# A change to a kernel

A Trainium2 kernel in Tile for eight cores. Each change is traced through the code before it is run; then its result is given, and at the end why.

## The inputs

From the reference program:

~~~python
kernel_name = 'mk_seq_preln_d2_jaxref_r8_88e21c'
~~~

The reference program's inputs, by name, type and shape, before any split over the cores:

~~~text
L0_attn_x: bfloat16 [16, 256, 128]
L0_attn_W1: bfloat16 [128, 128]
L0_attn_b1: bfloat16 [128]
L0_attn_W2: bfloat16 [128, 16]
L0_attn_b2: bfloat16 [16]
L0_attn_W3: bfloat16 [128, 16]
L0_attn_b3: bfloat16 [16]
L0_attn_A: bfloat16 [128, 16]
L0_ffn_Wr: bfloat16 [128, 9]
L0_ffn_Wg: bfloat16 [9, 128, 352]
L0_ffn_Wu: bfloat16 [9, 128, 352]
L0_ffn_Wd: bfloat16 [9, 352, 128]
L1_attn_Wk: bfloat16 [128, 128]
L1_attn_Wq: bfloat16 [128, 128]
L1_attn_Wv: bfloat16 [128, 128]
L1_attn_Wu: bfloat16 [128, 128]
L1_attn_kln_w: bfloat16 [8]
L1_attn_kln_b: bfloat16 [8]
L1_attn_qln_w: bfloat16 [8]
L1_attn_qln_b: bfloat16 [8]
L1_ffn_centroids: bfloat16 [64, 128]
L1_ffn_expert_biases: bfloat16 [64]
L1_ffn_Ws_up: bfloat16 [128, 64]
L1_ffn_Ws_down: bfloat16 [64, 128]
L1_ffn_W_up: bfloat16 [64, 128, 64]
L1_ffn_W_down: bfloat16 [64, 64, 128]
~~~

## The kernel

This version passes the check below. Parts that the changes do not touch are left out, as marked.

~~~python
import contextlib
import numpy as np
import concourse.bass as bass
import concourse.tile as tile
from concourse import mybir
BF = mybir.dt.bfloat16
F32 = mybir.dt.float32
ACT = mybir.ActivationFunctionType
ALU = mybir.AluOpType
AX = mybir.AxisListType
P = 128
H = 128
E0, I0 = 9, 352
NI = E0 * I0
E1, F1 = 64, 64
HEADS, S = 16, 8
EPS = 1e-5
NSEL = (8, 0)
BIAS = {"t": 100, "a0": 47.5, "a1": 40, "r0": 51.5, "s0": 31.7, "r1": 16.7, "s1": 15.7, "f0": 16.9, "su": 4.2, "q0": 20.7, "f1": -7.3, "g1": 10.6, "q1": 24.4, "e0": 12.1, "o0": 29.6, "e1": 25.5, "o1": 27.0, "u0": 19.0, "d0": 16.6, "u1": 14.2, "d1": -12.4}
CFG = {'g1': 14, 'q1': 3, 'r0': 3, 'u0': 0, 'last': 4, 'ev': (), 'pm': (), 'fa': (), 'dx': (4, 0), 'za': (0, 1), 'xa': ()}
SAFE = 75.0
def input_shard_spec():
    return {"L0_attn_x": (("core_a", "core_b", "hbm"), None, None)}
def kernel(tc, ins, outs):
    nc = tc.nc
    out = outs[0]
    with contextlib.ExitStack() as es:
        cp = es.enter_context(tc.tile_pool(name="const", bufs=1))
        rp = es.enter_context(tc.tile_pool(name="ring", bufs=1))
        banks = [es.enter_context(tc.tile_pool(name=f"ps{k}", bufs=1, space=bass.MemoryType.PSUM)) for k in range(8)]
        plan = Plan(nc, tc, cp, banks, {"A": 1, "B": 2, "C": 3, "M": 8, "S": 4}, {"sg": 31, "hd": 6, "cwb": 4})
        plan.rp = rp
        Kern(tc, ins, out, cp, plan).run()
def make_consts():
    p = np.arange(P)
    ident = np.eye(P, dtype=np.float32)
    cm = ident - (p[:, None] // S == p[None, :] // S) / float(S)
    rep = np.zeros((P, P), np.float32)
    rep[:S] = (p[None, :] % S) == np.arange(S)[:, None]
    cen = ident - 1.0 / P
    bf = np.concatenate([ident, cen, cm, rep], 1)
    m4 = ((p[:, None] // S) % 4 == np.arange(4)[None, :]).astype(np.float32)
    f32 = np.concatenate([ident, np.full((P, 64), -0.5, np.float32), m4], 1).astype(np.float32)
    e, j, m = np.arange(P)[:, None, None], np.arange(max(NSEL))[None, :, None], np.arange(P)[None, None, :]
    sel = (e == 2 * j + m // F1).astype(np.float32).reshape(P, -1)
    as_bf = lambda a: (np.ascontiguousarray(a, np.float32).view(np.uint32) >> 16).astype(np.uint16)
    return {"bf": as_bf(bf), "f32": f32, "sel": as_bf(sel)}
def _np_shape(shape, idx):
    if not isinstance(idx, tuple):
        idx = (idx,)
    out, box = [], []
    for d, n in enumerate(shape):
        k = idx[d] if d < len(idx) else slice(None)
        if isinstance(k, slice):
            r = range(*k.indices(n))
            out.append(len(r))
            box.append((r[0], r[-1] + 1))
        else:
            box.append((k, k + 1))
    return tuple(out), tuple(box)
def _rearranged(shape, pattern, sizes):
# ... lines 62 to 75 left out
    size = dict(sizes)
    for g, n in zip(lhs, shape):
        known = int(np.prod([size[a] for a in g if a in size] or [1]))
        for a in g:
            if a not in size:
                size[a] = n // known
    return tuple(int(np.prod([size[a] for a in g])) for g in rhs)
class View:
    def __init__(self, buf, chain, shape, box, dt):
        self.buf, self.chain, self.shape, self.box, self.dt = buf, chain, shape, box, dt
    def _with(self, step, shape, box=None):
        return View(self.buf, self.chain + [step], shape, self.box if box is None else box, self.dt)
    def __getitem__(self, idx):
        shape, box = _np_shape(self.shape, idx)
        return self._with(("__getitem__", (idx,), {}), shape, box if not self.chain else None)
    def rearrange(self, pattern, **kw):
        return self._with(("rearrange", (pattern,), kw), _rearranged(self.shape, pattern, kw))
    def unsqueeze(self, d):
        return self._with(("unsqueeze", (d,), {}), self.shape[:d] + (1,) + self.shape[d:])
    def to_broadcast(self, shape):
        return self._with(("to_broadcast", (shape,), {}), tuple(shape))
    def real(self):
        ap = self.buf.tile
        for m, a, k in self.chain:
            ap = getattr(ap, m)(*a, **k)
        return ap
class Buf:
    def __init__(self, shape, dt, name, space, tile=None):
        self.shape, self.dt, self.name, self.space, self.tile = tuple(shape), dt, name, space, tile
        self.writes, self.reads, self.users, self.ready = [], [], [], 0.0
        self.slot = None
    def __getitem__(self, idx):
        return View(self, [], self.shape, tuple((0, n) for n in self.shape), self.dt)[idx]
class Op:
    __slots__ = ("eng", "obj", "method", "args", "kw", "dur", "succ", "npred", "ready", "rank", "bias", "allocs",
                 "start", "end", "i", "stage", "np0", "rd0", "views", "ins", "cols", "small", "low")
class Engine:
    def __init__(self, plan, eng, obj):
        self._plan, self._eng, self._obj = plan, eng, obj
    def __getattr__(self, method):
        return lambda *a, **k: self._plan.record(self._eng, self._obj, method, a, k)
class Plan:
    HOP = {"PE": 0.2, "ACT": 0.18, "DVE": 0.17, "POOL": 0.15, "SP": 0.0}
    OWN = {"PE": 0.0, "ACT": 0.06, "DVE": 0.06, "POOL": 0.1, "SP": 0.0}
    def __init__(self, nc, tc, cp, banks, caps, rings):
        self.nc, self.tc, self.cp, self.banks, self.caps, self.rings = nc, tc, cp, banks, caps, rings
        self.ops, self.stage, self.arena = [], "a0", None
        self.vector, self.scalar, self.gpsimd = Engine(self, "DVE", nc.vector), Engine(self, "ACT", nc.scalar), Engine(self, "POOL", nc.gpsimd)
        self.tensor, self.sync = Engine(self, "PE", nc.tensor), Engine(self, "SP", nc.sync)
        self.n = 0
    def buf(self, shape, dt, name, space="sb"):
        self.n += 1
        return Buf(shape, dt, f"{name}_{self.n}", space)
    def edge(self, a, b, hop=0.0):
        if a is not b:
            a.succ.append((b, hop))
            b.npred += 1
    def record(self, eng, obj, method, args, kw):
# ... lines 134 to 140 left out
        op.views = w + r
        hit = lambda x, y: all(a < d and c < b for (a, b), (c, d) in zip(x, y))
        preds = {}
        for v in r:
# ... lines 145 to 167 left out
    def cost(self, op, w, r):
        eng, m, kw = op.eng, op.method, op.kw
        free = lambda v: int(np.prod(v.shape[1:]))
        op.cols = 0
        op.small = 0
# ... lines 173 to 198 left out
    def run(self):
# ... lines 200 to 235 left out
        ready = [op for op in ops if op.npred == 0]
        tick, cols, warm, t_small = 0, 0.0, False, None
        order = []
        while ready:
            best = None
            slot_of = {}
            for op in ready:
                t = max(free[op.eng], op.ready)
                ok, sl = True, []
                for b in op.allocs:
                    pool = ring[b.space[5:]] if b.space.startswith("ring:") else bank
                    if pool is bank:
                        held = sum(1 for x in bank if x[1] is not None and x[1].space == b.space)
                        if held >= self.caps[b.space]:
                            ok = False
                            break
                    c = [(x[0], k) for k, x in enumerate(pool) if x[1] is None and k not in [q for p_, q in sl if p_ is pool]]
                    if not c:
                        ok = False
                        break
                    tf, k = min(c)
# ... lines 257 to 286 left out
            end = op.end + (2.4 if eng == "SP" else 0.0)
            for b, (pool, k) in zip(op.allocs, sl):
                pool[k][1] = b
                b.slot = (pool is bank, k)
# ... lines 291 to 306 left out
    def issue(self):
        ET = mybir.EngineType
        with self.tc.manual_schedule(engines={ET.PE, ET.Activation, ET.DVE, ET.Pool}):
            for op in self.order:
                for v in op.views:
                    b = v.buf
                    if b.tile is None:
                        if b.space == "sb" and self.arena:
                            b.tile = self.arena.take(b)
                        elif b.space == "sb":
                            b.tile = self.cp.tile(list(b.shape), b.dt, name=b.name)
                        elif b.slot[0]:
                            b.tile = self.banks[b.slot[1]].tile(list(b.shape), b.dt, name=f"bank{b.slot[1]}")
                        else:
                            b.tile = self.rp.tile(list(b.shape), b.dt, name=f"{b.space[5:]}{b.slot[1]}")
                f = lambda v: v.real() if isinstance(v, View) else v
                op.ins = getattr(op.obj, op.method)(*[f(a) for a in op.args], **{k: f(v) for k, v in op.kw.items()})
class Arena:
    def __init__(self, tiles):
        self.tiles, self.k, self.at = tiles, 0, 0
    def take(self, b):
        n = int(np.prod(b.shape[1:])) * (2 if b.dt == F32 else 1)
        if self.at + n > self.tiles[self.k].shape[1]:
            self.k, self.at = self.k + 1, 0
        ap = self.tiles[self.k][0:b.shape[0], self.at:self.at + n]
        self.at += n + n % 2
        if b.dt == F32:
            ap = ap.bitcast(F32)
        if len(b.shape) > 2:
            names = "abcd"[:len(b.shape) - 1]
            ap = ap.rearrange("p (%s) -> p %s" % (" ".join(names), " ".join(names)), **dict(zip(names, b.shape[1:])))
        return ap
class Pool:
    def __init__(self, plan, space):
        self.plan, self.space = plan, space
    def tile(self, shape, dt, name="t", bufs=None):
        space = "ring:" + name if name in self.plan.rings else self.space
        return self.plan.buf(shape, dt, name, space)
class Kern:
    def __init__(self, tc, ins, out, cp, plan):
        self.tc, self.rnc, self.ins, self.out, self.cp = tc, tc.nc, ins, out, cp
        self.nc = self.plan = plan
        self.wp = Pool(plan, "sb")
        self.psA, self.psB, self.psC, self.psM, self.psS = (Pool(plan, k) for k in "ABCMS")
        self.dma_q, self.dma_t, self.dma_done = 0.72, 1.0, []
    def const(self, shape, dt, name):
        return Buf(shape, dt, name, "sb", self.cp.tile(shape, dt, name=name))
    def dma(self, q, out, src, slow=False):
        (self.rnc.sync if q == "sy" else self.rnc.scalar).dma_start(out=out.real(), in_=src)
        size = int(np.prod(out.shape)) * (4 if out.dt == F32 else 2)
        self.dma_q = max(self.dma_q + 0.36, self.dma_done[-8] + 0.7 if len(self.dma_done) >= 8 else 0.0)
        self.dma_t = max(self.dma_t, self.dma_q) + size / 334e3 * (2 if slow else 1)
        out.buf.ready = self.dma_t + 0.95
        self.dma_done.append(out.buf.ready)
    def load(self, q, shape, src, name, dt=BF, slow=False):
        t = self.const(shape, dt, name)
        self.dma(q, t[:], src, slow)
        return t
    def setup(self):
        nc, ins = self.rnc, self.ins
        sy, sc, ga = "sy", "sc", self.plan.gpsimd
        x = ins["L0_attn_x"]
        consts = make_consts()
        cb = nc.inline_tensor(consts["bf"], name="kc_bf")
        cf = nc.inline_tensor(consts["f32"], name="kc_f32")
        csel = nc.inline_tensor(consts["sel"], name="kc_sel")
        cbt = self.const([P, 256], BF, "cb")
        cbt2 = self.const([P, 256], BF, "cb2")
        cbv = cb[:, :].bitcast(BF)
        wc = (self.const([P, 128], BF, "w1"), self.const([P, 32], BF, "w23"))
        self.wrn = self.const([P, E0], BF, "wrn")
        bb = self.const([P, 128], BF, "b1")
        self.cb2 = self.const([2, 160], BF, "csb")
        b1 = ins["L0_attn_b1"][:].partition_broadcast(P)
        xb = self.const([P, 2, 2, H], BF, "xb")
        self.xb = [xb[:, b] for b in range(2)]
        self.dma("sy", xb[:], x.rearrange("b (p i) d -> p b i d", i=2))
        self.dma("sc", cbt[:], cbv[:, 0:256])
        self.dma("sy", wc[0][:], ins["L0_attn_W1"][:, :])
        self.rnc.scalar.preload_act_table(ACT.Softplus)
        self.dma("sc", bb[:], b1)
        self.dma("sy", wc[1][:, 0:16], ins["L0_attn_W2"][:, :])
        self.dma("sc", wc[1][:, 16:32], ins["L0_attn_W3"][:, :])
        for q, k, c in (("sy", "2", slice(128, 144)), ("sc", "3", slice(144, 160)), ("sy", "1", slice(0, 128))):
            self.dma(q, self.cb2[1:2, c], ins["L0_attn_b" + k][:].unsqueeze(0))
        self.dma("sy", self.wrn[:], ins["L0_ffn_Wr"][:, :])
        cft = self.load(sc, [P, cf.shape[1]], cf[:, :], "cf", F32)
        self.wc, self.bb = wc, bb
        self.idf = cft[:, 0:128]
        msk = cft[:, 192:196]
        self.ident = cbt[:, 0:128]
        self.cen = cbt[:, 128:256]
        cm = cbt2[:, 0:128]
        rep = cbt2[0:8, 128:256]
        self.neghalf = self.const([P, 2], F32, "neghalf")
        ga.memset(self.neghalf[:], -0.5)
        self.neg1 = self.const([P, P], BF, "neg1")
        ga.memset(self.neg1[:], -1.0)
        self.eps = self.const([P, 1], F32, "eps")
        ga.memset(self.eps[:], EPS)
        self.one = self.const([P, 1], F32, "one")
        ga.memset(self.one[:], 1.0)
        self.wg = self.load(sy, [P, E0, I0], ins["L0_ffn_Wg"].rearrange("e h i -> h e i"), "wg")
        self.wu = self.load(sy, [P, E0, I0], ins["L0_ffn_Wu"].rearrange("e h i -> h e i"), "wu")
        wd_src = ins["L0_ffn_Wd"].rearrange("e i h -> i e h")
        self.wd = self.const([P, E0, 3, H], BF, "wd")
        for c in range(3):
            r = min(128, I0 - 128 * c)
            self.dma("sy", self.wd[0:r, :, c, :], wd_src[128 * c:128 * c + r])
        self.dma("sy", cbt2[:], cbv[:, 256:512])
        nat = {}
        for n in ("Wq", "Wk", "Wv", "Wu"):
            nat[n] = self.load(sy, [P, P], ins["L1_attn_" + n][:, :], "nat" + n)
        w8 = self.const([S, 4], BF, "lnwb8")
        for i, n in enumerate(("qln_w", "qln_b", "kln_w", "kln_b")):
            self.dma("sy", w8[:, i:i + 1], ins["L1_attn_" + n][:].unsqueeze(1))
        cent_nat = self.load(sy, [E1, P], ins["L1_ffn_centroids"][:, :], "cent_nat")
        self.ebias = self.const([P, E1], BF, "ebias")
        self.dma("sy", self.ebias[:], ins["L1_ffn_expert_biases"][:].partition_broadcast(P))
        self.sel = self.load(sy, [P, max(NSEL), P], csel[:, :].bitcast(BF).rearrange("e (j m) -> e j m", m=P), "sel")
        self.wsu = self.load(sy, [P, F1], ins["L1_ffn_Ws_up"][:, :], "wsu")
        self.wsd = self.load(sy, [F1, H], ins["L1_ffn_Ws_down"][:, :], "wsd")
        self.wup = self.load(sy, [P, E1, F1], ins["L1_ffn_W_up"].rearrange("e d f -> d e f"), "wup", slow=True)
        self.wdn = self.load(sy, [P, E1 // 2, H], ins["L1_ffn_W_down"].rearrange("(j e) f d -> (e f) j d", e=2), "wdn",
                             slow=True)
        self.lw = self.const([1, 4, S], BF, "lnwb_row")
        for i, n in enumerate(("qln_w", "qln_b", "kln_w", "kln_b")):
            self.dma("sy", self.lw[:, i, :], ins["L1_attn_" + n][:].unsqueeze(0))
        self.nat, self.cm, self.rep, self.w8, self.msk, self.cent_nat = nat, cm, rep, w8, msk, cent_nat
        self.vext = []
        for b in range(2):
            v = self.const([P, 2, HEADS, S + 1], BF, f"vext{b}")
            ga.memset(v[:], 1.0)
            self.vext.append(v)
    def setup2(self):
        nc, nat, cm = self.nc, self.nat, self.cm
        self.wqkv = self.const([P, 384], BF, "wqkv")
        ps = self.psM.tile([P, 512], F32, name="M")
        nc.tensor.matmul(ps[:, 0:128], lhsT=nat["Wq"][:], rhs=cm, start=True, stop=True)
        nc.tensor.matmul(ps[:, 128:256], lhsT=nat["Wk"][:], rhs=cm, start=True, stop=True)
        nc.tensor.matmul(ps[:, 256:384], lhsT=nat["Wv"][:], rhs=self.ident, start=True, stop=True)
        nc.tensor.matmul(ps[:, 384:512], lhsT=nat["Wu"][:], rhs=self.ident, start=True, stop=True)
        nc.scalar.activation(out=self.wqkv[:], in_=ps[:, 0:384], func=ACT.Copy)
        self.wut = self.const([P, 128], BF, "wut")
        nc.scalar.activation(out=self.wut[:], in_=ps[:, 384:512], func=ACT.Copy)
        ps2 = self.psM.tile([P, 512], F32, name="M")
        nc.tensor.matmul(ps2[:, 128:192], lhsT=self.cent_nat[:], rhs=self.ident[0:64, 0:64], start=True, stop=True)
        cT = self.const([P, E1], BF, "centT")
        nc.scalar.activation(out=cT[:], in_=ps2[:, 128:192], func=ACT.Copy)
        nc.tensor.matmul(ps2[:, 0:64], lhsT=self.cen, rhs=cT[:], start=True, stop=True)
        nc.tensor.matmul(ps2[:, 64:68], lhsT=self.rep, rhs=self.w8[:], start=True, stop=True)
        self.cent = self.const([P, E1], F32, "cent")
        nc.scalar.activation(out=self.cent[:], in_=ps2[:, 0:64], func=ACT.Copy)
        self.wbf = self.const([P, 4], F32, "lnwb")
        nc.vector.tensor_copy(self.wbf[:], ps2[:, 64:68])
        self.qwb = self.const([P, 2], F32, "qwb")
        nc.vector.tensor_scalar(out=self.qwb[:], in0=self.wbf[:, 0:2], scalar1=self.wbf[:, 2:3], scalar2=None, op0=ALU.mult)
    def rsqrt(self, ss, shape, scale, ph):
        nc, wp = self.nc, self.wp
        v = wp.tile(shape, F32, name="rq_v")
        y = wp.tile(shape, F32, name="rq_y")
        self.tab(nc.scalar.activation(out=v[:], in_=ss[:], func=ACT.Ln, scale=scale, bias=self.eps[:, 0:1]), ph)
        self.tab(nc.scalar.activation(out=y[:], in_=v[:], func=ACT.Exp, scale=-0.5), ph)
        return y
    def tab(self, op, phase):
        self.phases.setdefault(phase, []).append(op)
    def tables(self):
        prev = []
        for k, ops in sorted(self.phases.items()):
            if k > 1:
                a = self.nc.scalar
                ld = a.preload_act_table_set("natural_log_exp_and_others") if k % 2 else a.preload_act_table(ACT.Silu)
                for op in prev:
                    self.after(ld, op)
                for op in ops:
                    self.after(op, ld)
            prev = ops
    def after(self, a, b):
        if a is not None and b is not None:
            self.plan.edge(b, a)
    def evac(self, on_act, out, in_):
        self.nev = getattr(self, "nev", -1) + 1
        if on_act != (self.nev in CFG["ev"]):
            return self.nc.scalar.activation(out=out, in_=in_, func=ACT.Copy)
        return self.nc.vector.tensor_copy(out, in_)
    def stats(self, xf, behind=None):
        nc, wp = self.nc, self.wp
        st = wp.tile([P, 2, 6], F32, name="st")
        mv = wp.tile([P, 2, 2], F32, name="mv")
# ... lines 496 to 499 left out
        rs = wp.tile([P, 2], F32, name="rs")
        ve = wp.tile([P, 2], F32, name="ve")
        self.mk["ve"] = nc.vector.tensor_scalar(out=ve[:], in0=mv[:, :, 1], scalar1=EPS, scalar2=None, op0=ALU.add)
        nc.gpsimd.tensor_tensor(out=rs[:], in0=ve[:], in1=self.neghalf[:, 0:2], op=ALU.pow)
        self.mk['var'] = ve
        return mv, rs
    def transpose(self, xf, f32, on_act, natural=False, behind=None):
        nc, wp = self.nc, self.wp
        dt = F32 if f32 else BF
        pt = self.psM.tile([P, 2, H], dt, name="M")
        for i in range(2):
            self.mk["T"] = nc.tensor.transpose(pt[:, i, :], xf[:, i, :], self.idf if f32 else self.ident)
            self.after(self.mk["T"], behind)
        xT = wp.tile([H, 2, P], dt, name="xTf" if f32 else "xTb", bufs=2 if f32 else 4)
        o = xT[:].rearrange("h i p -> h (i p)").rearrange("h (p i) -> h i p", i=2) if natural else xT[:]
        self.evac(on_act, o, pt[:])
        return xT
    def normalize(self, xf, mv, rs, behind=None):
        xn = self.wp.tile([P, 2, H], BF, name="xnb")
        self.nn = getattr(self, "nn", -1) + 1
        if self.nn in CFG["xa"]:
            nm = self.wp.tile([P, 2], F32, name="nm")
            nr = self.wp.tile([P, 2], F32, name="nr")
            self.nc.gpsimd.tensor_scalar(out=nm[:], in0=mv[:, :, 0], scalar1=-1.0, scalar2=None, op0=ALU.mult)
            self.nc.gpsimd.tensor_tensor(out=nr[:], in0=nm[:], in1=rs[:], op=ALU.mult)
            for i in range(2):
                self.mk["xn"] = self.nc.scalar.activation(out=xn[:, i, :], in_=xf[:, i, :], func=ACT.Identity,
                                                          scale=rs[:, i:i + 1], bias=nr[:, i:i + 1])
            return xn
        for i in range(2):
            self.mk["xn"] = self.nc.vector.tensor_scalar(
                out=xn[:, i, :], in0=xf[:, i, :], scalar1=mv[:, i, 0:1], scalar2=rs[:, i:i + 1],
                op0=ALU.subtract, op1=ALU.mult)
            self.after(self.mk["xn"], behind)
        return xn
    def setup1(self):
        nc = self.nc
        pw = self.psM.tile([P, 160], F32, name="M")
        for w, c in zip(self.wc, (slice(0, 128), slice(128, 160))):
            nc.tensor.matmul(pw[:, c], lhsT=self.neg1[:], rhs=w[:], start=True, stop=True)
            if c.start == 0:
                self.ncs = self.const([P, 128], F32, "ncs")
                nc.scalar.activation(out=self.ncs[:], in_=pw[:, c], func=ACT.Copy)
            nc.scalar.activation(out=self.cb2[0:1, c], in_=pw[0:1, c], func=ACT.Copy)
    def setup1b(self):
        nc = self.nc
        pw = self.psM.tile([P, E0], F32, name="M")
        nc.tensor.matmul(pw[:], lhsT=self.cen, rhs=self.wrn[:], start=True, stop=True)
        self.wr = self.const([P, E0], F32, "wr")
        nc.scalar.activation(out=self.wr[:], in_=pw[:], func=ACT.Copy)
    def l0_attn_a(self, b):
        x = self.xb[b]
        return self.transpose(x, False, True), self.stats(x), self.mk["var"]
    def l0_attn(self, b, xT, mr, ve):
        nc, wp = self.nc, self.wp
        x = self.xb[b]
        mv, rs = mr
        ms = wp.tile([P, 2, 2], BF, name="ms")
        nc.gpsimd.tensor_copy(ms[:, :, 0], mv[:, :, 0])
        nc.gpsimd.tensor_tensor(out=ms[:, :, 1], in0=ve[:], in1=rs[:], op=ALU.mult)
        pm = self.psM.tile([2, 2, P], BF, name="M")
        for i in range(2):
            nc.tensor.transpose(pm[:, i, :], ms[:, i, :], self.ident)
        mr = wp.tile([2, 2, P], BF, name="mr")
        nc.scalar.activation(out=mr[:], in_=pm[:], func=ACT.Copy)
        dl = wp.tile([P, 2, H], F32, name="dl")
        ps = self.psA.tile([P, 2, 128], F32, name="A")
        for i in range(2):
            nc.tensor.matmul(ps[:, i, :], lhsT=xT[:, i, :], rhs=self.wc[0][:], start=True, stop=not CFG["za"][b])
            if CFG["za"][b]:
                nc.tensor.matmul(ps[:, i, :], lhsT=mr[:, i, :], rhs=self.cb2[:, 0:128], start=False, stop=True)
        if CFG["za"][b]:
            for i in range(2):
                self.tab(nc.scalar.activation(out=dl[:, i], in_=ps[:, i, :], func=ACT.Softplus, scale=rs[:, i:i + 1]), 1)
        else:
            zc = wp.tile([P, 2, 128], F32, name="zc")
            z = wp.tile([P, 2, 128], F32, name="z")
            for i in range(2):
                nc.vector.scalar_tensor_tensor(out=zc[:, i, :], in0=self.ncs[:], scalar=mv[:, i, 0:1], in1=ps[:, i, :],
                                               op0=ALU.mult, op1=ALU.add)
            for i in range(2):
                nc.vector.scalar_tensor_tensor(out=z[:, i, :], in0=zc[:, i, :], scalar=rs[:, i:i + 1], in1=self.bb[:],
                                               op0=ALU.mult, op1=ALU.add)
            for i in range(2):
                self.tab(nc.scalar.activation(out=dl[:, i], in_=z[:, i, :], func=ACT.Softplus), 1)
        r2 = wp.tile([P, 2], F32, name="r2")
        r3 = wp.tile([P, 2], F32, name="r3")
        nc.gpsimd.tensor_tensor(out=r2[:], in0=rs[:], in1=rs[:], op=ALU.mult)
        nc.gpsimd.tensor_tensor(out=r3[:], in0=r2[:], in1=rs[:], op=ALU.mult)
        pb = self.psA.tile([P, 2, 32], F32, name="A")
        for i in range(2):
            nc.tensor.matmul(pb[:, i, :], lhsT=xT[:, i, :], rhs=self.wc[1][:], start=True, stop=False)
            nc.tensor.matmul(pb[:, i, :], lhsT=mr[:, i, :], rhs=self.cb2[:, 128:160], start=False, stop=True)
        bc = wp.tile([P, 2, 32], F32, name="bc")
        nc.scalar.activation(out=bc[:], in_=pb[:], func=ACT.Copy)
        pr = wp.tile([P, 2, 16], F32, name="pr")
        rss = wp.tile([P, 2], F32, name="rss")
        for i in range(2):
            nc.vector.scalar_tensor_tensor(out=pr[:, i, :], in0=bc[:, i, 0:16], scalar=r3[:, i:i + 1], in1=bc[:, i, 16:32],
                                           op0=ALU.mult, op1=ALU.mult, accum_out=rss[:, i:i + 1])
        return mv, rss, dl
    def l0_attn_c(self, b, mv, rss, dl, behind=None):
        nc, wp = self.nc, self.wp
        x = self.xb[b]
        u = wp.tile([P, 2, H], F32, name="u")
        x1 = wp.tile([P, 2, H], F32, name="x1")
        for i in range(2):
            ui = nc.vector.scalar_tensor_tensor(out=u[:, i, :], in0=x[:, i, :], scalar=mv[:, i, 0:1], in1=dl[:, i, :],
# ... lines 608 to 613 left out
    def l0_route(self, b, x1, m=None):
        nc, wp = self.nc, self.wp
# ... lines 616 to 619 left out
        pr = self.psM.tile([P, 2, E0], F32, name="M")
        for i in range(2):
            nc.tensor.matmul(pr[:, i, :], lhsT=xr[:, i, :], rhs=self.wr[:], start=True, stop=True)
        xn = self.normalize(x1, mv, rs, m.get("cw"))
        xT = self.transpose(xn, False, True)
        m2["xn"], m2["T"] = self.mk["xn"], self.mk["T"]
        lg = wp.tile([P, 2, E0], F32, name="lg")
        for i in range(2):
            nc.vector.tensor_scalar(out=lg[:, i, :], in0=pr[:, i, :], scalar1=rs[:, i:i + 1], scalar2=None, op0=ALU.mult)
        m8 = wp.tile([P, 2, 8], F32, name="m8")
        for i in range(2):
            nc.vector.max(out=m8[:, i, :], in_=lg[:, i, :])
        av = wp.tile([P, 2], F32, name="av")
        nc.vector.tensor_reduce(out=av[:], in_=m8[:, :, 0:2], axis=AX.X, op=ALU.add)
        d = wp.tile([P, 2, E0], F32, name="d")
        nc.vector.scalar_tensor_tensor(out=d[:], in0=av[:].unsqueeze(2).to_broadcast([P, 2, E0]), scalar=-0.5,
                                       in1=lg[:], op0=ALU.mult, op1=ALU.add)
        th = wp.tile([P, 2, E0], F32, name="th")
        self.tab(nc.scalar.activation(out=th[:], in_=d[:], func=ACT.Tanh), 2)
        msk = wp.tile([P, 2, E0], F32, name="msk")
        for i in range(2):
            nc.vector.tensor_scalar(out=msk[:, i, :], in0=lg[:, i, :], scalar1=m8[:, i, 1:2], scalar2=0.5,
                                    op0=ALU.is_ge, op1=ALU.mult)
        cw = wp.tile([P, 2, E0], BF, name="cw0")
        m2["cw"] = nc.vector.scalar_tensor_tensor(out=cw[:], in0=th[:], scalar=1.0, in1=msk[:], op0=ALU.add, op1=ALU.mult)
        return (xn, xT, cw), m2
    def l0_scale(self, b, xn, xT, cw):
        nc, wp = self.nc, self.wp
        xs = wp.tile([H, E0, 2, P], BF, name="xs")
        yield xs
        d0 = CFG["dx"][b]
        dg = self.p0[b]
        for e0 in range(d0, E0, 4):
            n = min(4, E0 - e0)
            for i in range(2):
                nc.gpsimd.tensor_tensor(out=dg[:, e0 // 4, 0:n, i, :], in0=self.ident.unsqueeze(1).to_broadcast([P, n, P]),
                                        in1=cw[:, i, e0:e0 + n].unsqueeze(2).to_broadcast([P, n, P]), op=ALU.mult)
        if b == 1:
            yield
        for e0 in range(0, E0, 2):
            n = min(2, E0 - e0)
            pb = (self.psM if b else self.psB).tile([P, 2, 2, P], F32, name="M" if b else "B")
            if e0 >= d0:
                for i in range(2):
                    nc.tensor.matmul(pb[:, 0:n, i, :], lhsT=xn[:, i, :], rhs=dg[:, e0 // 4, e0 % 4:e0 % 4 + n, i, :],
                                     start=True, stop=True)
                nc.scalar.activation(out=xs[:, e0:e0 + n], in_=pb[:, 0:n], func=ACT.Copy)
            else:
                for e in range(n):
                    for i in range(2):
                        nc.tensor.matmul(pb[:, e, i, :], lhsT=cw[:, i, e0 + e:e0 + e + 1].to_broadcast([P, P]),
                                         rhs=self.ident, start=True, stop=True)
                nc.vector.tensor_tensor(out=xs[:, e0:e0 + n], in0=pb[:, 0:n],
                                        in1=xT[:].unsqueeze(1).to_broadcast([H, n, 2, P]), op=ALU.mult)
            yield
    def l0_ffn(self, b, x1, xT, xs, scale=None):
        nc, wp = self.nc, self.wp
        xTf = xT[:].rearrange("h i t -> h (i t)")
        acc = self.psC.tile([P, 2, H], F32, name="C")
# ... lines 679 to 682 left out
        for gi, grp in enumerate(groups):
# ... lines 684 to 686 left out
            pg = self.psA.tile([P, 2, 256], F32, name="A")
            pu = self.psB.tile([P, 2, 256], F32, name="B")
            sg = wp.tile([P, 2, 256], BF, name="sg", bufs=32)
            hd = wp.tile([P, 2, 256], BF, name="hd", bufs=6)
            stage = self.plan.stage
            self.plan.stage = "g1" if b else "f0"
            for k, (e, c, _) in enumerate(grp):
                nc.tensor.matmul(pg[0:r, k, :], lhsT=self.wg[:, e, c * 128:c * 128 + r], rhs=xTf, start=True, stop=True)
            sl = nc.scalar.activation(out=sg[0:r, 0:n, :], in_=pg[0:r, 0:n, :], func=ACT.Silu)
            self.tab(sl, 4 if b and gi >= CFG["g1"] else 2)
            self.plan.stage = stage
            for k, (e, c, _) in enumerate(grp):
                nc.tensor.matmul(pu[0:r, k, :], lhsT=self.wu[:, e, c * 128:c * 128 + r],
                                 rhs=xs[:, e].rearrange("h i t -> h (i t)"), start=True, stop=True)
            if (b, gi) in CFG["fa"]:
                ub = wp.tile([P, 2, 256], BF, name="sg")
                nc.scalar.activation(out=ub[0:r, 0:n, :], in_=pu[0:r, 0:n, :], func=ACT.Copy)
                pu = ub
            nc.vector.tensor_tensor(out=hd[0:r, 0:n, :], in0=pu[0:r, 0:n, :], in1=sg[0:r, 0:n, :], op=ALU.mult)
            for k, (e, c, _) in enumerate(grp):
                for i in range(2):
                    last = grp is groups[-1] and k == n - 1 and i == 1
                    nc.tensor.matmul(acc[:, i, :], lhsT=hd[0:r, k, i * 128:(i + 1) * 128], rhs=self.wd[0:r, e, c, :],
                                     start=first, stop=last)
                    first = False
        x2 = wp.tile([P, 2, H], F32, name="x2")
        nc.vector.tensor_tensor(out=x2[:], in0=x1[:], in1=acc[:], op=ALU.add)
        return x2
    def l1_qk(self, b, x2):
        nc, wp = self.nc, self.wp
        act = b == 0
        xn = self.normalize(x2, *self.stats(x2))
        xT = self.transpose(xn, False, act, natural=True)
        ps = self.psM.tile([P, 2, 256], F32, name="M")
        pv = self.psM.tile([P, 2, 128], F32, name="M")
        for i in range(2):
            nc.tensor.matmul(ps[:, i, :], lhsT=xT[:, i, :], rhs=self.wqkv[:, 0:256], start=True, stop=True)
        for i in range(2):
            nc.tensor.matmul(pv[:, i, :], lhsT=xT[:, i, :], rhs=self.wqkv[:, 256:384], start=True, stop=True)
        vx = self.vext[b]
        self.evac(act, vx[:, :, :, 0:S], pv[:].rearrange("p i (h s) -> p i h s", s=S))
        sq = wp.tile([P, 2, 256], BF, name="sq")
        nc.scalar.activation(out=sq[:], in_=ps[:], func=ACT.Square)
        ss = wp.tile([P, 2, 32], F32, name="ss")
        nc.vector.tensor_reduce(out=ss[:], in_=sq[:].rearrange("p i (h s) -> p i h s", s=S), axis=AX.X, op=ALU.add)
        rs = self.rsqrt(ss, [P, 2, 32], 1.0 / S, CFG["q1"] if b else 3)
        qk = wp.tile([P, 2, 32, S], BF, name="qk")
        nc.vector.tensor_tensor(out=qk[:], in0=ps[:].rearrange("p i (h s) -> p i h s", s=S),
                                in1=rs[:].unsqueeze(3).to_broadcast([P, 2, 32, S]), op=ALU.mult)
        pt = self.psM.tile([P, 2, 2, P], BF, name="M")
        for i in range(2):
            for w in range(2):
                nc.tensor.transpose(pt[:, w, i, :], qk[:, i, w * 16:(w + 1) * 16, :].rearrange("p h s -> p (h s)"),
                                    self.ident)
        kT = wp.tile([P, 2, P], BF, name="kT")
        self.evac(act, kT[:], pt[:, 1])
        qT = wp.tile([P, 2, P], BF, name="qT")
        nc.vector.tensor_scalar(out=qT[:], in0=pt[:, 0], scalar1=self.qwb[:, 0:1], scalar2=self.qwb[:, 1:2],
                                op0=ALU.mult, op1=ALU.add)
        qm = wp.tile([P, 4, 2, P], BF, name="qm")
        for j in range(4):
            nc.vector.tensor_scalar(out=qm[:, j], in0=qT[:], scalar1=self.msk[:, j:j + 1], scalar2=None, op0=ALU.mult)
        return kT, qm
    def safe_flag(self):
        nc, wp = self.nc, self.wp
        pw = wp.tile([1, 2, S], F32, name="g_pw")
        nc.vector.tensor_tensor(out=pw[:], in0=self.lw[:, 0:2, :], in1=self.lw[:, 2:3, :].to_broadcast([1, 2, S]), op=ALU.mult)
        p2 = wp.tile([1, 2, S], F32, name="g_p2")
        nc.vector.tensor_tensor(out=p2[:], in0=pw[:], in1=pw[:], op=ALU.mult)
        nb = wp.tile([1, 2], F32, name="g_nb")
        nc.vector.tensor_reduce(out=nb[:, 0:1], in_=p2[:, 0, :], axis=AX.X, op=ALU.max)
        nc.vector.tensor_reduce(out=nb[:, 1:2], in_=p2[:, 1, :], axis=AX.X, op=ALU.add)
        nc.vector.tensor_scalar(out=nb[:, 0:1], in0=nb[:, 0:1], scalar1=float(S), scalar2=None, op0=ALU.mult)
        half = wp.tile([1, 2], F32, name="g_half")
        nc.gpsimd.memset(half[:], 0.5)
        rt = wp.tile([1, 2], F32, name="g_rt")
        nc.gpsimd.tensor_tensor(out=rt[:], in0=nb[:], in1=half[:], op=ALU.pow)
        bd = wp.tile([1, 1], F32, name="g_bd")
        nc.vector.tensor_tensor(out=bd[:], in0=rt[:, 0:1], in1=rt[:, 1:2], op=ALU.add)
        fl = wp.tile([1, 1], mybir.dt.int32, name="g_fl")
        nc.vector.tensor_scalar(out=fl[:], in0=bd[:], scalar1=SAFE, scalar2=None, op0=ALU.is_lt)
        return fl
    def shifted_scores(self, b, kT, qm, p0, p1):
        nc, wp = self.nc, self.wp
        sc = 1.0 / float(np.sqrt(S))
        for h in range(HEADS):
            g, j = h // 4, h % 4
            r = slice(32 * g, 32 * g + 32)
            for i in range(2):
                n = P * (i + 1)
                ps = self.psM.tile([P, n], F32, name="M")
                nc.tensor.matmul(ps[:], lhsT=qm[r, j, i, :], rhs=kT[r].rearrange("p i t -> p (i t)")[:, 0:n], start=True,
                                 stop=True)
                sx = self.slow[i]
                nc.scalar.activation(out=sx[:], in_=ps[:], func=ACT.Copy, scale=sc)
                nc.gpsimd.affine_select(out=sx[:], in_=sx[:], compare_op=ALU.is_ge, fill=-3.0e38, base=P * i,
                                        pattern=[[-1, n]], channel_multiplier=1)
                m = self.slow[2][:, 2 * h + i:2 * h + i + 1]
                nc.vector.tensor_reduce(out=m, in_=sx[:], axis=AX.X, op=ALU.max)
                nc.vector.tensor_scalar(out=sx[:], in0=sx[:], scalar1=m, scalar2=-200.0, op0=ALU.subtract, op1=ALU.max)
                e = self.slow[3 + i]
                self.tab(nc.scalar.activation(out=e[:], in_=sx[:], func=ACT.Exp), 3)
                pt = self.psM.tile([P, 2, P], BF, name="M")
                for w in range(i + 1):
                    nc.tensor.transpose(pt[:, w, :], e[:, w * P:(w + 1) * P], self.ident)
                nc.vector.tensor_copy(p0[:, g, j, i, :], pt[:, 0, :])
                if i:
                    nc.vector.tensor_copy(p1[:, g, j, :], pt[:, 1, :])
    def shifted(self, x2, qk, p):
# ... lines 796 to 803 left out
        for b in range(2):
            plan = Plan(old.nc, old.tc, old.cp, old.banks, old.caps, old.rings)
            plan.rp, plan.arena, plan.stage = old.rp, Arena([wd, wg]), "u0"
            self.nc = self.plan = plan
            for pool in (self.wp, self.psA, self.psB, self.psC, self.psM, self.psS):
                pool.plan = plan
            for t in (x2[b], *qk[b], *p[b], self.vext[b]):
                t.writes, t.reads, t.users = [], [], []
            for t in vars(self).values():
                if isinstance(t, Buf):
                    t.writes, t.reads, t.users = [], [], []
            for v in (self.ident, self.idf, self.cen, self.msk, self.cm):
                v.buf.writes, v.buf.reads, v.buf.users = [], [], []
            self.phases = {}
# ... lines 818 to 829 left out
    def score_tile(self):
        self.nscore = getattr(self, "nscore", 0) + 1
        pool, name = self.psS, "S"
        return pool.tile([P, 512], F32, name=name)
    def l1_scores(self, b, kT, qm):
        nc, wp = self.nc, self.wp
        sc = 1.0 / float(np.sqrt(S))
        p0 = self.p0[b]
        p1 = wp.tile([P, 4, 4, P], BF, name="p1")
        rows = [slice(32 * g, 32 * g + 32) for g in range(4)]
        for kind in range(3):
            sp = [self.score_tile() for _ in range(4)]
# ... lines 842 to 847 left out
            for g in range(4):
                if kind < 2:
                    o = p0[:, g, 2 * kind:2 * kind + 2]
                    ex = nc.scalar.activation(out=o.rearrange("p j i t -> p (j i t)"), in_=sp[g][:], func=ACT.Exp, scale=sc)
                    o, n = o[:, :, 0, :], 2
                else:
# ... lines 854 to 859 left out
    def l1_out(self, b, x2, p0, p1):
        nc, wp = self.nc, self.wp
        vx = self.vext[b]
        ao = (self.psM if b else self.psC).tile([P, 2, HEADS, S + 1], F32, name="M" if b else "C")
# ... lines 864 to 868 left out
        rc = wp.tile([P, 2, HEADS], F32, name="rc")
        nc.vector.reciprocal(out=rc[:], in_=ao[:, :, :, S])
        an = wp.tile([P, 2, HEADS, S], BF, name="an")
        nc.vector.tensor_tensor(out=an[:], in0=ao[:, :, :, 0:S], in1=rc[:].unsqueeze(3).to_broadcast([P, 2, HEADS, S]),
                                op=ALU.mult)
        pt2 = self.psM.tile([P, 2, P], BF, name="M")
        for i in range(2):
            nc.tensor.transpose(pt2[:, i, :], an[:, i].rearrange("p h s -> p (h s)"), self.ident)
        aT = wp.tile([P, 2, P], BF, name="aT")
        self.evac(False, aT[:], pt2[:])
        po = self.psM.tile([P, 2, H], F32, name="M")
        for i in range(2):
            nc.tensor.matmul(po[:, i, :], lhsT=aT[:].rearrange("h i p -> h (i p)")[:, i::2], rhs=self.wut[:], start=True, stop=True)
        pT = self.psM.tile([H, 2, P], F32, name="M")
# ... lines 883 to 886 left out
        x3 = wp.tile([P, 2, H], F32, name="x3")
        nc.vector.tensor_tensor(out=x3[:], in0=x2[:], in1=po[:], op=ALU.add)
        xr = wp.tile([H, 2, P], F32, name="xTf")
        self.evac(False, xr[:], pT[:])
        return x3, xr
    def l1_route(self, b, x3, xr, ph=None):
        nc, wp = self.nc, self.wp
        ph = ph or (CFG["last"] if b else CFG["r0"])
        mv, rs = self.stats(x3)
        pr = self.psM.tile([P, 2, E1], F32, name="M")
        for i in range(2):
            nc.tensor.matmul(pr[:, i, :], lhsT=xr[:, i, :], rhs=self.cent[:], start=True, stop=True)
        hrs = wp.tile([P, 2], F32, name="hrs")
        nc.gpsimd.tensor_scalar(out=hrs[:], in0=rs[:], scalar1=-1.0 if ph % 2 else 0.5, scalar2=None, op0=ALU.mult)
        th = wp.tile([P, 2, E1], F32, name="th1")
        bi = wp.tile([P, 2, E1], F32, name="bi")
# ... lines 903 to 907 left out
        sg = wp.tile([P, 2, E1], F32, name="sg1")
        if ph % 2:
            l1 = wp.tile([P, 2, E1], F32, name="l1p")
# ... lines 911 to 914 left out
        m8 = wp.tile([P, 2, 8], F32, name="m81")
        wm = wp.tile([P, 2, E1], F32, name="wm")
        ws = wp.tile([P, 2], F32, name="ws")
        cw = wp.tile([P, 2, P], BF, name="cw1")
# ... lines 919 to 927 left out
        pt = self.psM.tile([P, 2, P], BF, name="M")
        for i in range(2):
            nc.tensor.transpose(pt[:, i, :], cw[:, i, :], self.ident)
        cwT = wp.tile([P, 2 * P], BF, name="cwT")
# ... lines 932 to 935 left out
        for j0 in range(NSEL[b], E1 // 2, 8):
            t = wp.tile([P, 8, 2 * P], BF, name="cwb")
# ... lines 938 to 942 left out
    def l1_ffn_up(self, b, xT, ph=None):
        nc, wp = self.nc, self.wp
        xTf = xT[:].rearrange("h i t -> h (i t)")
        p_s = self.psA.tile([P, 2, 256], F32, name="A")
        nc.tensor.matmul(p_s[0:64, 0, :], lhsT=self.wsu[:], rhs=xTf, start=True, stop=True)
        hs = wp.tile([64, 2, P], BF, name="hs")
# ... lines 949 to 951 left out
        for j0 in range(0, E1 // 2, 2):
            pu = self.psA.tile([P, 2, 256], F32, name="A")
# ... lines 954 to 957 left out
            sl = wp.tile([P, 2, 256], BF, name="sg", bufs=32)
# ... lines 959 to 962 left out
    def l1_ffn_down(self, b, x3, hs, sls, cwT, cwb):
        nc, wp = self.nc, self.wp
        acc = self.psC.tile([P, 2, H], F32, name="C")
        for i in range(2):
            nc.tensor.matmul(acc[:, i, :], lhsT=hs[:, i, :], rhs=self.wsd[:], start=(i == 0), stop=False)
        NJ = E1 // 2
        for j0 in range(0, NJ, 2):
            hd = wp.tile([P, 2, 256], BF, name="hd", bufs=6)
            if j0 < NSEL[b]:
                pb = self.psB.tile([P, 2, 256], F32, name="B")
# ... lines 973 to 983 left out
        y = wp.tile([P, 2, H], BF, name="yout")
        nc.vector.tensor_tensor(out=y[:], in0=x3[:], in1=acc[:], op=ALU.add)
        return y
    def gather(self, b, y, parts=1):
        tc, nc = self.tc, self.rnc
        if b not in self.every:
            self.every[b] = self.cp.tile([P, 8, 2 * H], BF, name=f"every{b}")
# ... lines 991 to 1002 left out
    def run(self):
        self.mk, self.phases, self.every = {}, {}, {}
        self.setup()
        self.cwd = [self.rnc.dram_tensor(f"cwd{b}", [E1, 2 * P], BF) for b in range(2)]
        self.p0 = [self.wp.tile([P, 4, 4, 2, P], BF, name="p0") for _ in range(2)]
# ... lines 1008 to 1018 left out
        x1, r0 = [None, None], [None, None]
        x1[0] = self.l0_attn_c(0, *at[0])
        self.plan.stage = "r0"
        r0[0], m = self.l0_route(0, x1[0])
# ... lines 1023 to 1028 left out
        r0[1], _ = self.l0_route(1, x1[1])
# ... lines 1030 to 1078 left out
~~~

## The check

Each version is built for the chip and then run in the instruction-level simulator with its race detector on. The run must end, and the outputs must be finite and agree with the reference within bounds. A version can fail by a data race, a semaphore race, a deadlock, NaN or inf, wrong values, a read of memory that it has not written, or a refusal by the build. The simulator fills memory that was never written with NaN and refuses most reads of bytes that still belong to an earlier tile. Tile gives a tile its slot at its first write; tiles of one tag take their slots in the order in which the code first writes them, while other ready work may be reordered; a deadlock over slots is found when the kernel is built.

## Change 1, to the kernel above

~~~diff
--- before.py
+++ after.py
@@ -17,7 +17,7 @@
 EPS = 1e-5
 NSEL = (8, 0)
 BIAS = {"t": 100, "a0": 47.5, "a1": 40, "r0": 51.5, "s0": 31.7, "r1": 16.7, "s1": 15.7, "f0": 16.9, "su": 4.2, "q0": 20.7, "f1": -7.3, "g1": 10.6, "q1": 24.4, "e0": 12.1, "o0": 29.6, "e1": 25.5, "o1": 27.0, "u0": 19.0, "d0": 16.6, "u1": 14.2, "d1": -12.4}
-CFG = {'g1': 14, 'q1': 3, 'r0': 3, 'u0': 0, 'last': 4, 'ev': (), 'pm': (), 'fa': (), 'dx': (4, 0), 'za': (0, 1), 'xa': ()}
+CFG = {'g1': 14, 'q1': 3, 'r0': 3, 'u0': 0, 'last': 4, 'ev': (), 'pm': (), 'fa': (), 'dx': (4, 0), "za": (0, 1), 'xa': ()}
 SAFE = 75.0
 def input_shard_spec():
     return {"L0_attn_x": (("core_a", "core_b", "hbm"), None, None)}
@@ -40,7 +40,7 @@
     cen = ident - 1.0 / P
     bf = np.concatenate([ident, cen, cm, rep], 1)
     m4 = ((p[:, None] // S) % 4 == np.arange(4)[None, :]).astype(np.float32)
-    f32 = np.concatenate([ident, np.full((P, 64), -0.5, np.float32), m4], 1).astype(np.float32)
+    f32 = m4
     e, j, m = np.arange(P)[:, None, None], np.arange(max(NSEL))[None, :, None], np.arange(P)[None, None, :]
     sel = (e == 2 * j + m // F1).astype(np.float32).reshape(P, -1)
     as_bf = lambda a: (np.ascontiguousarray(a, np.float32).view(np.uint32) >> 16).astype(np.uint16)
@@ -376,7 +376,10 @@
         wc = (self.const([P, 128], BF, "w1"), self.const([P, 32], BF, "w23"))
         self.wrn = self.const([P, E0], BF, "wrn")
         bb = self.const([P, 128], BF, "b1")
-        self.cb2 = self.const([2, 160], BF, "csb")
+        self.cb2 = [self.const([2, n], BF, f"csb16_{n}") for n in (128, 32)]
+        self.csb = [self.const([2, n], F32, f"csb{n}") for n in (128, 32)]
+        for t in self.cb2:
+            nc.gpsimd.memset(t[:].real(), 0.0)
         b1 = ins["L0_attn_b1"][:].partition_broadcast(P)
         xb = self.const([P, 2, 2, H], BF, "xb")
         self.xb = [xb[:, b] for b in range(2)]
@@ -387,14 +390,15 @@
         self.dma("sc", bb[:], b1)
         self.dma("sy", wc[1][:, 0:16], ins["L0_attn_W2"][:, :])
         self.dma("sc", wc[1][:, 16:32], ins["L0_attn_W3"][:, :])
-        for q, k, c in (("sy", "2", slice(128, 144)), ("sc", "3", slice(144, 160)), ("sy", "1", slice(0, 128))):
-            self.dma(q, self.cb2[1:2, c], ins["L0_attn_b" + k][:].unsqueeze(0))
+        for q, k, t in (("sy", "2", self.cb2[1][1:2, 0:16]), ("sc", "3", self.cb2[1][1:2, 16:32]),
+                        ("sy", "1", self.cb2[0][1:2, :])):
+            self.dma(q, t, ins["L0_attn_b" + k][:].unsqueeze(0))
         self.dma("sy", self.wrn[:], ins["L0_ffn_Wr"][:, :])
-        cft = self.load(sc, [P, cf.shape[1]], cf[:, :], "cf", F32)
         self.wc, self.bb = wc, bb
-        self.idf = cft[:, 0:128]
-        msk = cft[:, 192:196]
         self.ident = cbt[:, 0:128]
+        idf = self.const([P, P], F32, "idf")
+        ga.tensor_copy(idf[:], self.ident)
+        self.idf = idf[:]
         self.cen = cbt[:, 128:256]
         cm = cbt2[:, 0:128]
         rep = cbt2[0:8, 128:256]
@@ -414,6 +418,7 @@
             r = min(128, I0 - 128 * c)
             self.dma("sy", self.wd[0:r, :, c, :], wd_src[128 * c:128 * c + r])
         self.dma("sy", cbt2[:], cbv[:, 256:512])
+        msk = self.load(sy, [P, 4], cf[:, :], "msk", F32)[:]
         nat = {}
         for n in ("Wq", "Wk", "Wv", "Wu"):
             nat[n] = self.load(sy, [P, P], ins["L1_attn_" + n][:, :], "nat" + n)
@@ -535,12 +540,14 @@
     def setup1(self):
         nc = self.nc
         pw = self.psM.tile([P, 160], F32, name="M")
-        for w, c in zip(self.wc, (slice(0, 128), slice(128, 160))):
-            nc.tensor.matmul(pw[:, c], lhsT=self.neg1[:], rhs=w[:], start=True, stop=True)
-            if c.start == 0:
+        for k, c in ((0, slice(0, 128)), (1, slice(128, 160))):
+            nc.tensor.matmul(pw[:, c], lhsT=self.neg1[:], rhs=self.wc[k][:], start=True, stop=True)
+            if k == 0:
                 self.ncs = self.const([P, 128], F32, "ncs")
                 nc.scalar.activation(out=self.ncs[:], in_=pw[:, c], func=ACT.Copy)
-            nc.scalar.activation(out=self.cb2[0:1, c], in_=pw[0:1, c], func=ACT.Copy)
+        for k, c in ((1, slice(128, 160)), (0, slice(0, 128))):
+            nc.scalar.activation(out=self.csb[k][:], in_=self.cb2[k][:], func=ACT.Copy)
+            nc.scalar.activation(out=self.csb[k][0:1, :], in_=pw[0:1, c], func=ACT.Copy)
     def setup1b(self):
         nc = self.nc
         pw = self.psM.tile([P, E0], F32, name="M")
@@ -554,20 +561,20 @@
         nc, wp = self.nc, self.wp
         x = self.xb[b]
         mv, rs = mr
-        ms = wp.tile([P, 2, 2], BF, name="ms")
+        ms = wp.tile([P, 2, 2], F32, name="ms")
         nc.gpsimd.tensor_copy(ms[:, :, 0], mv[:, :, 0])
         nc.gpsimd.tensor_tensor(out=ms[:, :, 1], in0=ve[:], in1=rs[:], op=ALU.mult)
-        pm = self.psM.tile([2, 2, P], BF, name="M")
-        for i in range(2):
-            nc.tensor.transpose(pm[:, i, :], ms[:, i, :], self.ident)
-        mr = wp.tile([2, 2, P], BF, name="mr")
+        pm = self.psM.tile([2, 2, P], F32, name="M")
+        for i in range(2):
+            nc.tensor.transpose(pm[:, i, :], ms[:, i, :], self.idf)
+        mr = wp.tile([2, 2, P], F32, name="mr")
         nc.scalar.activation(out=mr[:], in_=pm[:], func=ACT.Copy)
         dl = wp.tile([P, 2, H], F32, name="dl")
         ps = self.psA.tile([P, 2, 128], F32, name="A")
         for i in range(2):
             nc.tensor.matmul(ps[:, i, :], lhsT=xT[:, i, :], rhs=self.wc[0][:], start=True, stop=not CFG["za"][b])
             if CFG["za"][b]:
-                nc.tensor.matmul(ps[:, i, :], lhsT=mr[:, i, :], rhs=self.cb2[:, 0:128], start=False, stop=True)
+                nc.tensor.matmul(ps[:, i, :], lhsT=mr[:, i, :], rhs=self.csb[0][:], start=False, stop=True)
         if CFG["za"][b]:
             for i in range(2):
                 self.tab(nc.scalar.activation(out=dl[:, i], in_=ps[:, i, :], func=ACT.Softplus, scale=rs[:, i:i + 1]), 1)
@@ -589,7 +596,7 @@
         pb = self.psA.tile([P, 2, 32], F32, name="A")
         for i in range(2):
             nc.tensor.matmul(pb[:, i, :], lhsT=xT[:, i, :], rhs=self.wc[1][:], start=True, stop=False)
-            nc.tensor.matmul(pb[:, i, :], lhsT=mr[:, i, :], rhs=self.cb2[:, 128:160], start=False, stop=True)
+            nc.tensor.matmul(pb[:, i, :], lhsT=mr[:, i, :], rhs=self.csb[1][:], start=False, stop=True)
         bc = wp.tile([P, 2, 32], F32, name="bc")
         nc.scalar.activation(out=bc[:], in_=pb[:], func=ACT.Copy)
         pr = wp.tile([P, 2, 16], F32, name="pr")
~~~

### Trace

1. Hunks in order.
 - `CFG`: only the quotes around `za` change.
 - `make_consts`: `f32 = m4`, so `kc_f32` goes from [128,196] to [128,4].
 - `setup`, first: `self.cb2` becomes a list of BF tiles [2,128] and [2,32], with raw Pool memsets to 0; `self.csb` is a list of F32 tiles of the same shapes.
 - `setup`, second: the three bias DMAs target row 1 of the new tiles; the `cft` load goes; `idf` becomes an F32 [128,128] tile copied from `self.ident` on Pool.
 - `setup`, third: `msk` is loaded [128,4] F32 on the sync queue after `cbt2`.
 - `setup1`: both matmuls into `pw`, then for k=1 and k=0 two ACT copies into `csb[k]`.
 - `l0_attn`: `ms`, `pm`, `mr` become F32; the transpose uses `self.idf`; both rank-2 matmuls take `mr` and `csb`.

2. The `za` entry stays `(0, 1)`. `CFG["za"][0]` is 0 and `CFG["za"][1]` is 1, so b=0 still takes the `zc`/`z` path with `self.ncs` and `self.bb`, and b=1 the Softplus directly on `ps`. No behaviour moves.

3. Who still wants the removed columns of `cf`? The printed slices of `cft` were 0:128 (`idf`) and 192:196 (`msk`). Columns 128:192, all -0.5, have no printed reader; `self.neghalf` has its own memset. The new `msk` reads `cf[:, :]`, shape [128,4], into [P,4] F32: shapes and dtype match, 16 bytes per partition. `load(...)[:]` gives a View, so `self.msk[:, j:j + 1]` in `l1_qk` and `v.buf` in `shifted` both work. The local `msk` is bound before `self.nat, self.cm, self.rep, self.w8, self.msk, ... =`.

4. Is `self.ident` bound when `ga.tensor_copy(idf[:], self.ident)` runs? Two lines above is `self.ident = cbt[:, 0:128]`. `ga` is `self.plan.gpsimd`, so the copy is recorded, in the same positional form as `nc.gpsimd.tensor_copy(ms[:, :, 0], mv[:, :, 0])`. Both operands are SBUF, legal for Pool. Ones and zeros survive bf16 to fp32 exactly. The printed readers are the F32 transposes, recorded later in PE code; Tile orders PE behind the Pool write by the tile access.
 In `shifted`, `self.idf.buf` has its lists cleared; its `tile` is set by `const`, so the bytes stay.

5. The raw memset: `nc, ins = self.rnc, self.ins`, so `nc.gpsimd.memset(t[:].real(), 0.0)` emits directly. `const` passes `self.cp.tile(...)` as `tile`, so `real()` applies `__getitem__` to a real tile. Start partition 0, two partitions, BF: plain. The memset writes row 1 as well, and the DMAs then write `self.cb2[1][1:2, 0:16]`, `[1:2, 16:32]` and `self.cb2[0][1:2, :]`. Could the memset land after a DMA and erase a bias? It is emitted first and overlaps the DMA target, so Tile's write-after-write tracking puts a wait on each DMA. The Plan does not see the memset, but it only chooses an order; semaphores come from Tile. No cycle is possible there: the memset waits for nothing.

6. Coverage of `cb2`: row 0 of each tile is zero from the memset; row 1 columns 0:128, 0:16 and 16:32 come from b1, b2, b3. So `activation(out=self.csb[k][:], in_=self.cb2[k][:], func=ACT.Copy)` reads only written bytes. The ACT start partition is 0 on both sides. This answers the uninitialised-read question.

7. Order inside `csb`. For k=1: a write of rows 0-1 from `cb2[1]`, then row 0 from `pw[0:1, 128:160]`. For k=0: the same with `pw[0:1, 0:128]`. The two writes overlap in row 0. The boxes intersect ((0,2) against (0,1)), and both Tile and the recorder see the overlap; the recorder's edge lines (145-167) are left out, but the printed `hit` takes boxes. If they were swapped, row 0 would be 0 and the mean term would vanish; Tile's dependency tracking is by emission order, and both run on ACT, whose queue the Trainium skill's PSUM page calls strict FIFO. The final content is row 0 = -colsum(W), row 1 = bias.
 `pw` holds 160 fp32 = 640 bytes, one bank. The second matmul's start clears bits, not data, and nothing accumulates there; `pw[:, 0:128]` stays readable.

8. `pm` at [2,2,128] F32 is 1024 bytes, within one 2 KiB bank. The transpose takes F32 `ms[:, i, :]` [128,2] with an F32 identity and an F32 output: the dtype of input and output agree, as the PSUM page asks of transposes. `mr` is [2,2,128] F32, fully written by one ACT copy; both columns of `ms` are written by Pool (`mv[:, :, 0]` and `ve * rs`, SBUF only).

9. The matmul operands: `mr[:, i, :]` is [2,128] F32 and `csb[0][:]` is [2,128] F32, `csb[1][:]` [2,32] F32. Both sides start at partition 0 and share K=2, and neither matmul mixes dtypes. The group mixes a bf16 product and an fp32 product, but PSUM accumulates fp32, so the sum is well formed. Algebra: mean·(-colsum) + ve·rs·bias, then times rs gives bias since ve·rs² = 1. Unchanged, with less rounding.

10. Can the start of i=1 fall between the start and the accumulate of i=0 in one bank? The skill says such a start clears the bank's bits, so the later accumulate would overwrite. Source order is start 0, accumulate 0, start 1, accumulate 1. The Plan may reorder, and the lines of `record` that would tie these together are left out, so this cannot be decided from print. The diff adds no matmul and no new open group. It remains the one open risk.

11. Other names. The printed uses of `self.cb2` are all converted to indices. `vars(self)` in `shifted` skips lists, but `cb2` and `csb` are used only in layer 0. Const tags `idf`, `msk`, `csb128`, `csb32`, `csb16_128`, `csb16_32` are distinct from Plan names, which end in `_{n}`; `csb16` is no Plan name. No tag is reused in the bufs=1 pool.
 Space: `cft` frees 784 bytes; `idf`, `msk`, `csb` add 1168; two `mr` add 1024. Growth is about 1.4 KiB; the total cannot be formed.

12. Weighing: no certain fault was found. The riskiest new access is the two-row read of `cb2[k]`, closed by `nc.gpsimd.memset(t[:].real(), 0.0)` together with the three DMAs; the unseen grouping on PE comes second. The forecast is that the version passes.

Verdict before the run: it passes the check (chance of passing: 87 in 100).

### Result

The version passed the check.

## Why change 1 passed

A near version read memory that it had not written, or went out of bounds:

~~~text
concourse.bass_interp.WorkerFailure: Worker process crashed during simulation: 1 (exit code 1), 2 (exit code 1), 3 (exit code 1), 4 (exit code 1), 5 (exit code 1), 6 (exit code 1), 7 (exit code 1), 8 (exit code 1)
Worker 1 raised RuntimeError: Attempt to read data for sbuf tensor csb16_130 (id: 12) accessed memory that's partially uninitialized
(The other workers' errors are in this exception's `raised`, and on stderr.)
~~~

From that version to this one (the hunks that bear on the fault; 5 others are left out):

~~~diff
--- before.py
+++ after.py
@@ -377,6 +377,8 @@
         self.wrn = self.const([P, E0], BF, "wrn")
         bb = self.const([P, 128], BF, "b1")
-        self.cb2 = self.const([2, 160], BF, "csb16")
-        self.csb = self.const([2, 160], F32, "csb")
+        self.cb2 = [self.const([2, n], BF, f"csb16_{n}") for n in (128, 32)]
+        self.csb = [self.const([2, n], F32, f"csb{n}") for n in (128, 32)]
+        for t in self.cb2:
+            nc.gpsimd.memset(t[:].real(), 0.0)
         b1 = ins["L0_attn_b1"][:].partition_broadcast(P)
         xb = self.const([P, 2, 2, H], BF, "xb")
@@ -389,12 +391,13 @@
         self.dma("sy", wc[1][:, 0:16], ins["L0_attn_W2"][:, :])
         self.dma("sc", wc[1][:, 16:32], ins["L0_attn_W3"][:, :])
-        cft = self.load(sy, [P, cf.shape[1]], cf[:, :], "cf", F32)
-        for q, k, c in (("sy", "2", slice(128, 144)), ("sc", "3", slice(144, 160)), ("sy", "1", slice(0, 128))):
-            self.dma(q, self.cb2[1:2, c], ins["L0_attn_b" + k][:].unsqueeze(0))
+        for q, k, t in (("sy", "2", self.cb2[1][1:2, 0:16]), ("sc", "3", self.cb2[1][1:2, 16:32]),
+                        ("sy", "1", self.cb2[0][1:2, :])):
+            self.dma(q, t, ins["L0_attn_b" + k][:].unsqueeze(0))
         self.dma("sy", self.wrn[:], ins["L0_ffn_Wr"][:, :])
         self.wc, self.bb = wc, bb
-        self.idf = cft[:, 0:128]
-        msk = cft[:, 192:196]
         self.ident = cbt[:, 0:128]
+        idf = self.const([P, P], F32, "idf")
+        ga.tensor_copy(idf[:], self.ident)
+        self.idf = idf[:]
         self.cen = cbt[:, 128:256]
         cm = cbt2[:, 0:128]
@@ -536,12 +540,13 @@
     def setup1(self):
         nc = self.nc
-        nc.gpsimd.tensor_copy(self.csb[:], self.cb2[:])
         pw = self.psM.tile([P, 160], F32, name="M")
-        for w, c in zip(self.wc, (slice(0, 128), slice(128, 160))):
-            nc.tensor.matmul(pw[:, c], lhsT=self.neg1[:], rhs=w[:], start=True, stop=True)
-            if c.start == 0:
+        for k, c in ((0, slice(0, 128)), (1, slice(128, 160))):
+            nc.tensor.matmul(pw[:, c], lhsT=self.neg1[:], rhs=self.wc[k][:], start=True, stop=True)
+            if k == 0:
                 self.ncs = self.const([P, 128], F32, "ncs")
                 nc.scalar.activation(out=self.ncs[:], in_=pw[:, c], func=ACT.Copy)
-            nc.scalar.activation(out=self.csb[0:1, c], in_=pw[0:1, c], func=ACT.Copy)
+        for k, c in ((1, slice(128, 160)), (0, slice(0, 128))):
+            nc.scalar.activation(out=self.csb[k][:], in_=self.cb2[k][:], func=ACT.Copy)
+            nc.scalar.activation(out=self.csb[k][0:1, :], in_=pw[0:1, c], func=ACT.Copy)
     def setup1b(self):
         nc = self.nc
~~~

The place most easily broken is the read `activation(out=self.csb[k][:], in_=self.cb2[k][:], func=ACT.Copy)`: it takes both rows of each BF tile, while the three bias DMAs fill only row 1 (`self.cb2[1][1:2, 0:16]`, `[1:2, 16:32]`, `self.cb2[0][1:2, :]`). `nc.gpsimd.memset(t[:].real(), 0.0)` writes both rows first, so row 0 holds zeros and no byte is unwritten. The memset and the DMAs are emitted directly, memset first, so Tile orders the overlapping writes and no bias is erased.

The near version had no memset. Its `nc.gpsimd.tensor_copy(self.csb[:], self.cb2[:])` read the whole [2,160] `csb16` tile, whose row 0 nobody wrote. The message names `csb16_130` as "partially uninitialized", which fits that tile; the tensor is named, the reader is not, and the Pool copy is its only printed reader. The rule comes from the check's statement and the message.

Row 0 is then replaced by `out=self.csb[k][0:1, :], in_=pw[0:1, c]`, recorded after the two-row copy; as long as the Plan issues the two in that order, the zeros never reach a matmul. In the kernel before the change, `self.cb2[0:1, c]` was itself written from `pw` before `l0_attn` read both rows; no full-tile read came earlier. A run on a chip: not run.

The trace in hindsight. The forecast was right. Step 6 decided it: row 0 from the memset, row 1 from the three DMAs, no gap; step 5 supplied the order. Recounted: `cft` frees 784 bytes; `idf`, `msk` and `csb` add 512 + 16 + 640 = 1168; the two `mr` tiles grow by 1024 together and the two `ms` tiles, which step 11 left out, by 16, a net of 1424.

Step 10 was left open because the lines of `record` are left out. The pass shows that the order built here gave values within bounds; it does not prove other orders. The passing version has the same matmul grouping as the kernel before. Step 7 also leaned on those unseen edges: Tile's tracking of overlapping writes only keeps the order in which the Plan issues them. The result settles that the fp32 operands build.

To carry over. When a change adds a full-tile copy or cast of a buffer whose rows have separate writers, check that every row it reads has been written before that copy, even a row the result overwrites afterwards.
